# A change to a kernel

A Trainium2 kernel in raw Bass. Each change is traced through the code before it is run; then its result is given, and at the end why.

## The inputs

From the reference program:

~~~python
kernel_name = 'mk_sandwich_d1_jaxref_r8_2bfc5d'
~~~

The reference program's inputs, by name, type and shape:

~~~text
L0_attn_x: float32 [8, 512, 128]
L0_attn_wq: float32 [1, 128, 128]
L0_attn_wk: float32 [1, 128, 128]
L0_attn_wv: float32 [1, 128, 128]
L0_attn_wo: float32 [1, 128, 128]
L0_ffn_g1: float32 [128]
L0_ffn_g2: float32 [128]
L0_ffn_w_down: float32 [128, 64]
L0_ffn_wq: float32 [64, 64]
L0_ffn_wk: float32 [64, 64]
L0_ffn_wv: float32 [64, 64]
L0_ffn_w_up: float32 [64, 128]
L0_ffn_router_w: float32 [128, 8]
L0_ffn_w1: float32 [8, 128, 256]
L0_ffn_w2: float32 [8, 256, 128]
L0_ffn_w3: float32 [8, 128, 256]
~~~

## The kernel

This version passes the check below. Parts that the changes do not touch are left out, as marked.

~~~python
from contextlib import ExitStack
import concourse.bass as bass
from concourse import mybir
F32 = mybir.dt.float32
U32 = mybir.dt.uint32
BF16 = mybir.dt.bfloat16
ACT = mybir.ActivationFunctionType
ALU = mybir.AluOpType
AX = mybir.AxisListType.X
P = 128
NB = 8
T = 512
NT = T // P
D = 128
L = 64
H = 16
HD = L // H
R = 4
G = H // R
SLOTS = 8
NE = 8
F = 256
FH = F // P
EPS = 1e-5
SCALE_A = 1.0 / D
SCALE_B = HD ** -0.5
A_BLOCKS = (((0, 0), (1, 0), (2, 0), (3, 0)), ((1, 1), (2, 1), (3, 1), (3, 3)), ((2, 2), (3, 2)))
PV_STEPS = ("m_pv0", "m_pv1", "f_pv2", "f_pv3")
O_STEPS = ("m_o0", "f_o1", "f_o2", "f_o3")
MAX_JOBS = [(3, r, 1) for r in range(R)] + [(2, r, 1) for r in range(R)] + [(1, 0, 2), (1, 2, 2), (0, 0, R)]
PT_AT = {0: 0, 1: 512, 3: 896}
EXPS = R + 1
ORDER = {
# ... lines 34 to 59 left out
FILL_ORDER = {
# ... lines 61 to 72 left out
SECOND_ORDER = {
# ... lines 74 to 88 left out
LEAD_ORDER = {
# ... lines 90 to 111 left out
TRAIL_ORDER = {
    "PE": """
        m_x1_0 f_pv2 m_shift0 m_x1_1 m_x1_2 m_e00 m_e01 f_o1 m_x1_3 m_e02 m_x1_4 m_e03 m_x1_5 f_pv3 m_x1_6
        m_e04 m_x1_7 m_x1_8 m_x1_9 m_x1_10 m_x2_0 p_hT m_x2_1 m_shift1 m_x2_2 p_cT f_o2 m_e10 m_x2_3 p_qkv0
        f_o3 m_e11 m_x2_4 p_qkv1 m_e12 m_x2_5 f_oT m_x2_6 m_e13 m_x2_7 m_x2_8 f_up m_pv0 m_x2_9 m_x2_10
        m_x3_0 m_e14 m_shift2 m_x3_1 m_e20 m_x3_2 m_e21 m_x3_3 m_e22 m_x3_4 m_x3_5 f_tT m_e23 m_x3_6 p_k0
        m_x3_7 p_k1 f_logits m_e24 m_x3_8 m_pv1 m_o0 m_x3_9 p_q0 m_x3_10 p_q1 m_shift3 f_rank m_e30 p_x0
        p_x1 p_x2 p_x3 m_e31 p_x4 p_x5 p_x6 m_e32 p_x7 m_e33 p_x8 p_x9 m_e34 p_x10""",
    "ACT": """
        f_pv2 m_e00 m_e01 m_e02 m_e03 f_pv3 p_keep p_hT m_e04 p_cT m_e10 p_qkv0 m_e11 p_qkv1 f_oT f_sq m_e12
        m_pv0 m_e13 m_e14 m_e20 m_e21 p_slot0 f_tT p_slot1 m_e22 m_e23 p_slot2 m_pv1 p_q0 f_exp p_q1 m_e24
        m_e30 m_e31 m_e32 m_e33 m_e34""",
    "DVE": """
        m_cut0 m_x1_0 p_rnorm m_shift0 m_x1_1 m_x1_2 m_x1_3 m_x1_4 p_stats m_x1_5 f_o1 p_norm m_x1_6 m_x1_7
        p_ms m_x1_8 m_x1_9 m_x1_10 m_cut1 m_x2_0 m_shift1 m_x2_1 f_o2 m_x2_2 f_o3 m_x2_3 m_x2_4 m_x2_5
        m_x2_6 m_x2_7 f_up m_x2_8 m_x2_9 m_x2_10 m_cut2 m_x3_0 f_ms m_shift2 m_x3_1 p_rope p_cut m_x3_2
        m_x3_3 m_x3_4 m_x3_5 p_k0 p_k1 m_x3_6 f_logits m_x3_7 f_route0 f_route1 m_x3_8 f_route2 f_route3
        m_o0 m_x3_9 m_x3_10 m_cut3 m_shift3 f_at f_rank p_x0 p_x1 p_x2 p_x3 p_x4 f_count p_x5 p_x6 p_x7 p_x8
        p_x9 p_x10""",
    "POOL": """
        p_x1 p_rstd p_rs p_rope p_cut f_rs f_t0 p_slots f_t1 f_send0 f_send1 f_send2 f_send3 f_send4 f_send5
        f_send6 f_send7""",
    "SP": """
        p_rows""",
}
DRAIN_ORDER = {
    "PE": """
        m_x1_0 f_pv2 m_shift0 m_x1_1 m_x1_2 m_e00 m_e01 f_o1 m_x1_3 m_e02 m_x1_4 m_e03 m_x1_5 f_pv3 m_x1_6
        m_e04 m_x1_7 m_x1_8 m_x1_9 m_x1_10 m_x2_0 m_x2_1 m_shift1 m_x2_2 f_o2 m_e10 m_x2_3 f_o3 m_e11 m_x2_4
        m_e12 m_x2_5 f_oT m_x2_6 m_e13 m_x2_7 m_x2_8 f_up m_pv0 m_x2_9 m_x2_10 m_x3_0 m_e14 m_shift2 m_x3_1
        m_e20 m_x3_2 m_e21 m_x3_3 m_e22 m_x3_4 m_x3_5 f_tT m_e23 m_x3_6 m_x3_7 f_logits m_e24 m_x3_8 m_pv1
        m_o0 m_x3_9 m_x3_10 m_shift3 f_rank m_e30 m_e31 m_e32 m_e33 m_e34""",
    "ACT": """
        f_pv2 m_e00 m_e01 m_e02 m_e03 f_pv3 m_e04 m_e10 m_e11 f_oT f_sq m_e12 m_pv0 m_e13 m_e14 m_e20 m_e21
        f_tT m_e22 m_e23 m_pv1 f_exp m_e24 m_e30 m_e31 m_e32 m_e33 m_e34""",
    "DVE": """
        m_cut0 m_x1_0 m_shift0 m_x1_1 m_x1_2 plan0 m_x1_3 m_x1_4 m_x1_5 f_o1 m_x1_6 m_x1_7 m_x1_8 m_x1_9 m_x1_10
        m_cut1 m_x2_0 m_shift1 m_x2_1 f_o2 m_x2_2 f_o3 m_x2_3 m_x2_4 plan1 plan2 m_x2_5 m_x2_6 m_x2_7 f_up m_x2_8 m_x2_9
        m_x2_10 m_cut2 m_x3_0 f_ms m_shift2 m_x3_1 m_x3_2 m_x3_3 m_x3_4 m_x3_5 m_x3_6 f_logits m_x3_7
        f_route0 f_route1 m_x3_8 f_route2 f_route3 m_o0 m_x3_9 m_x3_10 m_cut3 m_shift3 f_at f_rank f_count""",
    "POOL": """
        f_rs f_t0 f_t1 f_send0 f_send1 f_send2 f_send3 f_send4 f_send5 f_send6 f_send7""",
    "SP": """
        """,
}
LAST_ORDER = {
    "PE": """
        tile f_pv2 tile f_o1 f_pv3 tile f_o2 f_o3 tile f_oT tile f_up tile tile tile f_tT tile f_logits
        tile tile f_rank tile tile tile tile plan tile tile tile tile tile tile tile tile tile""",
    "ACT": """
        tile f_pv2 tile f_pv3 tile tile f_oT tile tile f_sq tile tile f_tT tile tile tile f_exp
        tile tile tile tile tile tile tile tile tile tile tile tile tile""",
    "DVE": """
        tile plan3 tile f_o1 tile f_o2 f_o3 tile tile f_up tile f_ms tile tile tile f_logits f_route0 tile
        f_route1 f_route2 f_route3 f_at f_rank plan4 tile plan5 tile tile tile plan6 tile tile tile tile
        tile tile tile tile tile tile""",
    "POOL": """
        tile tile tile tile tile tile f_rs f_t0 f_t1 tile tile tile tile f_send0 f_send1 f_send2 tile f_send3 f_send4
        tile f_send5 f_send6 tile f_send7 tile tile tile tile tile tile tile tile tile tile tile tile""",
    "SP": """
        """,
}
LISTS = {"a": FILL_ORDER, "ap": SECOND_ORDER, "apm": LEAD_ORDER, "pmf": TRAIL_ORDER, "mf": DRAIN_ORDER, "f": LAST_ORDER}
def steps(stages, engine):
    return [s for s in LISTS.get(stages, ORDER)[engine].split() if s[0] in stages or s[:4] in ("warm", "tile", "plan")]
def is_max(job):
    return job[1:3] == "_x"
def max_name(g, n):
    return f"m_x{g}_{n}" if g else f"p_x{n}"
def jobs(stages):
    return [s for s in steps(stages, "PE") if "_e" not in s and s[:4] not in ("warm", "tile", "plan")]
NTOK = NB * T
TOP = 2
ROW = D + 2
REGION = NTOK + P
TILES = (TOP * NTOK + NE * (P - 1)) // P
SPARE = TILES - TOP * NTOK // P
FULL = NTOK // P
BUFS = 8
E_CREDIT = BUFS
SOON = 4
EARLY = SOON * NE - (NE - 1)
LATE = TILES - EARLY
POWS = 5
PADS_AT = 21
GROUPS = {0: EARLY, EARLY: 24, EARLY + 24: LATE - 24}
EARLY_PAD, LATE_PAD = -(-EARLY // 4) * 4, -(-LATE // 4) * 4
DIFF_AT, SEL_AT, PLACE_AT, ROUTE_OPS = 12, 13, 21, 23
CREDIT = 1
N_FIRST, N_SECOND, N_CONSTS, N_WEIGHTS, N_FILLS = 4, 6, 13, 2 + NE, 6
ROUND = float(1 << 23)
FINAL_AT = [41 + 5 * b for b in range(NB - 1)]
LOAD_AT, SUM_AT, STATS_AT, MEAN_AT, POW_AT, CENTRE_AT, OUT_AT, STORE_AT = 3, 1, 2, 3, 3, 4, 9, 20
def tiles_before_end_of(b):
    return EARLY + NE if b < SOON - 1 else NE * (b + 1) + NE - 1
def due(n, lag):
    b = (n - lag - FINAL_AT[0]) // 5
    return b if 0 <= b < NB - 1 and FINAL_AT[b] + lag == n else None
def left(lag):
    return [b for b in range(NB) if b == NB - 1 or FINAL_AT[b] + lag > TILES]
KZ_WORDS = 2 * G * R * T // 2
KZ_FIRST = KZ_WORDS // 4
class Tile:
    def __init__(self, u, c):
        self.u, self.c, self.n = u, c, BUFS * u + c
        self.buf, self.half, self.turn = c % BUFS, c % 2, u + c // BUFS
    def __add__(self, d):
        return Tile(self.u, self.c + d)
    def exists(self):
        return not isinstance(self.n, int) or 0 <= self.n < TILES
def tile_step(k, body, begin=lambda first, count: None):
    if k in GROUPS:
        begin(k, GROUPS[k])
    body(Tile(0, k - 2))
class Batch:
    def __init__(self, n, parity):
        self.n, self.parity, self.now = n, parity, n + 1
class Rings:
    def __init__(self, full, free, order, before):
        self.full, self.free, self.before = full, free, before
        self.order = ([j for j in order if is_max(j)], [j for j in order if not is_max(j)])
    def index(self, job):
        ring = not is_max(job)
        return self.order[ring].index(job) + self.before[ring][1]
    def bank(self, job):
        return self.index(job) % 2 + (0 if is_max(job) else 2)
    def turns(self, job):
        return self.index(job) // 2
    def count(self, job):
        return self.turns_before(self.bank(job)) + self.turns(job) + 1
    def turns_before(self, bank):
        return self.before[bank // 2][0]
def wait(eng, sem, value):
    if not (isinstance(value, int) and value <= 0):
        eng.wait_ge(sem, value)
def program(nc, x, wq_a, wk_a, wv_a, wo_a, g1, g2, w_down, wq_b, wk_b, wv_b, w_up, router_w,
            w1, w2, w3, cos_a, sin_a, cos_b, sin_b, ident_f, future, future_t, first_slot, region_at,
            full_tiles, tile_numbers, up_to, result_at, before, padding, out):
    with ExitStack() as ctx:
        def sb(name, shape, dt=F32):
            return ctx.enter_context(nc.sbuf_tensor(name, shape, dt))
        def ps(name, shape, dt=F32):
            return ctx.enter_context(nc.psum_tensor(name, shape, dt))
        def sem(name):
            return ctx.enter_context(nc.semaphore(name))
        wqkv_a = sb("wqkv_a_sb", [P, 3 * D])
        wo_sb = sb("wo_sb", [P, D])
        wdown_sb = sb("wdown_sb", [P, L])
        wqkv_b = sb("wqkv_b_sb", [L, 3 * L])
        wup_sb = sb("wup_sb", [L, D])
        router_sb = sb("router_sb", [P, NE])
        g1_sb = sb("g1_sb", [P, 1])
        g2_sb = sb("g2_sb", [P, 1])
        cos_a_sb = sb("cos_a_sb", [P, NT, D])
        sin_a_sb = sb("sin_a_sb", [P, NT, D])
        cos_b_sb = sb("cos_b_sb", [P, 2, NT, L])
        sin_b_sb = sb("sin_b_sb", [P, 2, NT, L])
        idf = sb("idf", [P, P])
        idb = sb("idb", [P, P], BF16)
        future_sb = sb("future_sb", [P, R, P], BF16)
# ... lines 272 to 281 left out
        a_qkv = sb("a_qkv_sb", [P, NT, 3 * D])
        a_work = sb("a_work", [P, 2, NT * 2 * D])
        a_m1, a_m2 = (a_work[:, n, :].rearrange("p (t a d) -> p t a d", t=NT, a=2) for n in range(2))
        a_qT = sb("a_qT_sb", [P, T])
        a_kT = sb("a_kT_sb", [P, T])
# ... lines 287 to 290 left out
        a_ri = sb("a_ri", [P, NT])
        a_pT = a_work[:, :, :].rearrange("p n w -> p (n w)")[:, 0:3 * T].rearrange("p (n w) -> p n w", n=3)
        p_st = sb("p_st", [P, NT, 6])
        p_mv = sb("p_mv", [P, NT, 2])
        p_ve = sb("p_ve", [P, NT])
        p_rstd = sb("p_rstd", [P, NT])
        p_m1 = sb("p_m1", [P, NT])
        p_m2 = sb("p_m2", [P, NT])
        p_ms = sb("p_ms", [P, NT])
        p_rs = sb("p_rs", [P, NT])
        p_hT = sb("p_hT_sb", [P, T])
        p_cT = sb("p_cT_sb", [L, T])
        p_qk = sb("p_qk", [P, 2, NT, L])
        p_t1 = sb("p_t1", [P, 2, NT, L])
        h0 = p_t1[:, :, :, :].rearrange("p a t l -> p (a t l)").rearrange("p (t d) -> p t d", t=NT)
        p_t2 = sb("p_t2", [P, 2, NT, L])
        part1 = sb("part1", [P, 2, NT * H, HD], BF16)
        part2 = sb("part2", [P, 2, NT * H, HD], BF16)
        part3 = sb("part3", [P, 2, NT * H, HD], BF16)
        q_rows = sb("q_rows", [P, 2, NT, H, SLOTS, HD], BF16)
        k_rows = sb("k_rows", [P, NT, H, SLOTS, HD], BF16)
        k_all = sb("k_all", [P, G, T], BF16)
        kz = sb("kz", [P, 2, G, R, T], BF16)
        qT1 = sb("qT1", [P, 2, G, T], BF16)
        v_pad = sb("v_pad", [P, 2, NT, H, HD + 1])
        nmax = sb("nmax", [P, NT, H])
        qT2 = sb("qT2", [P, 2, T], BF16)
        pT = sb("pT", [P, 2, EXPS, 2 * T])
        oT_g = sb("oT_g", [P, 2, T])
        inv = sb("inv", [P, 2, NT, R])
        o_tok = sb("o_tok", [P, NT, L])
        oT_sb = sb("oT_sb", [L, T])
        m_sq = sb("m_sq", [P, NT])
        m_ms = sb("m_ms", [P, NT])
        m_rs = sb("m_rs", [P, NT])
        m_row = sb("m_row", [P, TOP, NT, ROW])
        m_tT = sb("m_tT", [P, T])
        slot_sb = sb("slot_sb", [P, NT, NE])
        region_sb = sb("region_sb", [P, NT, NE])
        before_sb = sb("before_sb", [P, P], BF16)
        ones = sb("ones", [P, P], BF16)
        result_sb = sb("result_sb", [P, TOP, NT])
        lgs = sb("lgs", [P, NT, NE])
        lg2 = sb("lg2", [P, NT, NE])
        e_tmp = sb("e_tmp", [P, NT, NE])
        top = sb("top", [P, NT, 5])
        hot = sb("hot", [P, TOP, NT, NE])
        sel = sb("sel", [P, NT, NE], BF16)
        sel_sum = sb("sel_sum", [P, NE])
        sel_before = sb("sel_before", [P, NT + 1, NE], BF16)
        totals = sb("totals", [P, NB + 1, NE])
        row_of = sb("row_of", [P, 2])
        place = sb("place", [P, NT, NE])
        place2 = sb("place2", [P, TOP, NT, NE])
        place_f = sb("place_f", [P, TOP, NT])
        place_u = sb("place_u", [P, TOP, NT], U32)
        def carve(tensor, shapes):
            views, at = [], 0
            for shape in shapes:
                size, names = 1, " ".join(f"d{n}" for n in range(len(shape)))
                for n in shape:
                    size *= n
                view = tensor[:, at:at + size]
                views.append(view.rearrange(f"p ({names}) -> p {names}",
                                            **{f"d{n}": v for n, v in enumerate(shape)}))
                at += -(-size // 4) * 4
            return views
        kz_words = kz[:, :, :, :, :].rearrange("p a g r t -> p a (g r t)").bitcast(F32)
        [w13] = carve(kz_words[:, 0, :], [[NE, 2 * F]])
        [w2_sb] = carve(a_p[:, :, :].rearrange("p t k -> p (t k)"), [[NE, FH, D]])
        x_rows, x_T, gate_col, pad_f, pad_uf, read_early, read_late = carve(
            a_qkv[:, :, :].rearrange("p t d -> p (t d)"),
            [[BUFS, ROW], [2, D], [BUFS], [NE], [NE], [2, EARLY_PAD], [2, LATE_PAD]])
        silu, hid, hid_T = carve(a_work[:, :, :].rearrange("p n w -> p (n w)"), [[2, F]] * 3)
        [y_rows] = carve(k_rows[:, :, :, :, :].rearrange("p t h s d -> p (t h s d)").bitcast(F32), [[BUFS, D]])
        [le] = carve(a_qT[:, :], [[NB, NE, NE]])
        up_to_sb, tiles_up, bound, lens, sums_at, ends, from_end, at_end = carve(
            a_kT[:, :], [[NE, NE], [(NB + 1) * NE], [(NB + 1) * NE], [NB * NE], [NB], [NB * NE + 1], [NB * NE + 2],
                         [NB * NE + 1]])
        change, parts_of, sums, tile_row, tile_at, tile_soon, whole, taken, within, shares = carve(
            a_xT[:, :], [[2, NB * NE + 1], [2, NB * NE + 1], [2], [1], [2], [2], [NE], [NE], [SOON * NE + 1],
                         [SOON * NE]])
        yin = [half.rearrange("p (n t d) -> p n t d", n=TOP, t=NT)
               for flat, count in ((kz_words[:, 1, :], 4),
                                   (q_rows[:, :, :, :, :, :].rearrange("p a t h s d -> p (a t h s d)").bitcast(F32), 2),
                                   (qT1[:, :, :, :].rearrange("p a g t -> p (a g t)").bitcast(F32), 2))
               for half in (flat[:, n * TOP * NT * D:(n + 1) * TOP * NT * D] for n in range(count))]
        pad_u, soon_u, early_u, late_u = (v.bitcast(U32) for v in (pad_uf, tile_soon, read_early, read_late))
        masks_in = pT[:, 0, 0, 0:3 * P].rearrange("p (n k) -> p n k", n=3)
        future_in, future_t_in, before_in = (masks_in[:, n, :] for n in range(3))
        dest = sb("dest", [P, BUFS], U32)
        token_rows = nc.dram_tensor("token_rows", (NE * REGION + SPARE * P, ROW), F32).ap()
        tile_table = nc.dram_tensor("tile_table", (2, EARLY), U32).ap()
        result_rows = nc.dram_tensor("result_rows", (TOP * NTOK + (NE + SPARE) * P, D), F32).ap()
        small = ps("small", [P, 4, T])
        wide = ps("wide", [P, 2, 2 * T])
        small_full = [sem(f"small_full{i}") for i in range(4)]
        small_free = [sem(f"small_free{i}") for i in range(4)]
        wide_full = [sem(f"wide_full{i}") for i in range(2)]
        wide_free = [sem(f"wide_free{i}") for i in range(2)]
        first_in = sem("first_in")
        second_in = sem("second_in")
        masks_done = sem("masks_done")
        consts_in = sem("consts_in")
        weights_in = sem("weights_in")
        fills = sem("fills")
        half_done = sem("half_done")
        x_first = sem("x_first")
        x_rest = sem("x_rest")
        names = ["a_stats", "a_var", "a_vareps", "a_rstd", "a_xn", "a_rope1_q", "a_rope1_k", "a_rope_q",
                 "a_rope_k", "a_nmax", "a_nbias",
                 "a_inv", "a_rstats", "a_rvar", "a_rvareps", "a_rrstd", "a_rn", "x1_ready",
                 "p_stats", "p_var", "p_vareps", "p_rstd", "p_h0", "p_kept", "p_w1", "p_w2", "p_ms", "p_rs",
                 "p_rope1", "p_rope", "p_part1", "p_rest1", "p_part2", "p_rest2", "p_part3", "p_rows", "p_qrows",
                 "sq_done", "m_ms", "m_rs", "m_t"]
        names += ["q_" + n for n in ("rope1", "rope", "part1", "rest1", "part2", "rest2", "part3")]
        S = {n: sem("s_" + n) for n in names}
        kz_in = sem("kz_in")
        route = sem("route")
        sent = sem("sent")
        tables_done = sem("tables_done")
        tiles_placed = sem("tiles_placed")
        tiles_read = sem("tiles_read")
        pads_done = sem("pads_done")
        spare_in = sem("spare_in")
        tables_in = sem("tables_in")
        pad_in = sem("pad_in")
        x_in = [sem(f"x_in{i}") for i in range(BUFS)]
        y_out = [sem(f"y_out{i}") for i in range(BUFS)]
        xT_full, xT_free, h_full, e_silu, hid_done, hT_full, hT_free, y_full, y_free, dest_done = (
            sem("e_" + n) for n in ("xT_full", "xT_free", "h_full", "silu", "hid_done", "hT_full", "hT_free",
                                    "y_full", "y_free", "dest_done"))
        yin_in = [sem(f"yin_in{i}") for i in range(NB)]
        pair_sum = sem("pair_sum")
        y_sum = sem("y_sum")
        soon_placed = sem("soon_placed")
        soon_out = sem("soon_out")
        soon_in = sem("soon_in")
        rows_at = sem("rows_at")
        cut = sem("cut")
        inv_done = sem("inv_done")
        filled = sem("filled")
        ones_set = sem("ones_set")
        top_exp = sem("top_exp")
# ... lines 435 to 443 left out
        FIRST = ("a", "ap", "apm", "apmf")
        LOOP = "apmf"
        LAST = ("pmf", "mf", "f")
        LOOPED = (len(FIRST), NB)
        def jobs_before(i):
            before = [j for k in range(i) for j in jobs((*FIRST, *[LOOP] * (NB - len(FIRST)), *LAST)[k])]
            maxima = sum(map(is_max, before))
            return [(n // 2, n % 2) for n in (maxima, len(before) - maxima)]
        def iterations(eng, body):
            def one(stages, i, parity, before):
                batch = {s: Batch(i - n, (parity - n) % 2) if s in stages else None for n, s in enumerate("apmf")}
                body(stages, batch["a"], batch["p"], batch["m"], batch["f"],
                     Rings(small_full, small_free, jobs(stages), before))
# ... lines 457 to 474 left out
        def wide_turns(m, w):
            return m.n * (G * EXPS // 2) + (w // 2 + CREDIT)
        def read_table(eng, table, first, count, top_value):
            return nc.values_load_multi_w_load_instructions(
                table[0:1, first:first + count], (eng.engine,), min_val=0, max_val=top_value,
                skip_runtime_bounds_check_because="the tables are built within these bounds")[1]
        def read_tiles(eng, kind, first, count, top_value):
            table, at = (early_u, first) if first < EARLY else (late_u, first - EARLY)
            return enumerate(read_table(eng, table[:, kind, :], at, count, top_value), first)
        def y_bank(tile):
            return wide[:, 1, T:T + D] if tile.n < EARLY else small[:, 2 + tile.half, 0:D]
        def first(batch):
            return isinstance(batch.n, int) and batch.n == 0
        def in_fill(batch):
            return isinstance(batch.n, int) and batch.n < 2
        def p_in_fill(batch):
            return isinstance(batch.n, int) and batch.n == 0
        def rotate_p(eng, ring, p, kinds, chain):
            if first(p):
                eng.wait_ge(fills, N_FILLS)
                eng.wait_ge(consts_in, 16 * N_CONSTS)
            for j in ("p_qkv0", "p_qkv1"):
                eng.wait_ge(small_free[ring.bank(j)], ring.count(j))
# ... lines 498 to 520 left out
        def rotate_a(eng, ring, a, kind):
            if first(a):
                eng.wait_ge(second_in, 16 * N_SECOND)
            for j in ("a_qkv2", "a_qkv3"):
                eng.wait_ge(small_free[ring.bank(j)], ring.count(j))
# ... lines 526 to 535 left out
        def held(eng, sem_, value):
            value = value if isinstance(value, int) else eng.compute_val(value)
            eng.wait_ge(half_done, 1)
            wait(eng, sem_, value)
        @block.sync
        def _(sp):
            def load_x(n, loaded):
                sp.dma_start(x1[:, n, :, :], x[n].rearrange("(t p) d -> p t d", p=P)).then_inc(loaded, 16)
# ... lines 544 to 563 left out
            def body(stages, a, p, m, f, ring):
                for step in steps(stages, "SP"):
                    if step == "p_rows":
                        if first(p):
                            sp.wait_ge(fills, N_FILLS)
                        c = sp.compute_val(ring.count("p_k1"))
                        sp.wait_ge(half_done, 1)
                        sp.wait_ge(small_free[ring.bank("p_k1")], c)
                        for r in range(R):
                            sp.dma_start(kz[32 * r:32 * r + 32, p.parity, :, r, :],
                                         k_all[32 * r:32 * r + 32, :, :]).then_inc(kz_in, 16)
# ... lines 575 to 591 left out
            def load_rows(tile):
                if tile.exists():
                    sp.wait_ge(xT_full, tile.n + (E_CREDIT + 1 - BUFS))
                    sp.wait_ge(dest_done, tile.n + (E_CREDIT + 1 - BUFS))
                    sp.dma_start(x_rows[:, tile.buf, :], token_rows[bass.ds(rows[tile.c], P), :])\
                        .then_inc(x_in[tile.buf], 16)
            def read_rows(first, count):
                rows.update(read_tiles(sp, 0, first, count, NE * REGION + (SPARE - 1) * P))
            def load_results(b, half):
                if half == 0:
                    for i in range(BUFS):
                        sp.wait_ge(y_out[i], 16 * len(range(i, tiles_before_end_of(b), BUFS)))
                part = slice(half * NT // 2, (half + 1) * NT // 2)
                for n in range(TOP):
                    at = n * NTOK + b * T
                    rows_ = result_rows[at:at + T, :].rearrange("(p t) d -> p t d", t=NT)
                    sp.dma_start(yin[b][:, n, part, :], rows_[:, part, :]).then_inc(yin_in[b], 16)
            def store(b, half):
                rows_ = out[b].rearrange("(t p) d -> p t d", p=P)
                part = slice(half * NT // 2, (half + 1) * NT // 2)
                sp.wait_ge(final_out, NT * b + (half + 1) * NT // 2)
                sp.dma_start(rows_[:, part, :], x1[:, b, part, :]).then_inc(out_done, 16)
            def batch_step(n):
                for half in range(2):
                    if due(n, STORE_AT + half) is not None:
                        store(due(n, STORE_AT + half), half)
                    if due(n, LOAD_AT + half) is not None:
                        load_results(due(n, LOAD_AT + half), half)
            def body_of_step(s):
                load_rows(s + 2)
                batch_step(s.n)
            def write_pads():
                sp.wait_ge(pads_done, 1)
                for e, row in enumerate(read_table(sp, pad_u, 0, NE, NE * REGION - P)):
                    sp.dma_start(token_rows[bass.ds(row, P), :], padding[e]).then_inc(pad_in, 16)
# ... lines 627 to 649 left out
        def _(pe):
            def keep_warm(count):
                for _ in range(count):
                    pe.matmul(wide[:, 1, T:2 * T], ones[:, :], ones[:, :].unsqueeze(1).to_broadcast([P, NT, P]),
                              start=True, stop=True)
            def take(ring, job, after=(), alone=False):
                need = {ring.bank(job): ring.turns(job)}
                for j in after:
                    need[ring.bank(j)] = max(need.get(ring.bank(j), 0), ring.turns(j) + 1)
                for bank, turns in need.items():
                    (held if alone else wait)(pe, small_free[bank], ring.turns_before(bank) + turns)
                return small[:, ring.bank(job), :]
            def full(ring, job, last):
                last.then_inc(small_full[ring.bank(job)], 1)
# ... lines 664 to 697 left out
            def transposes(ring, job, source, rows, ident, after=(), alone=False):
                bank = take(ring, job, after, alone)
                for t in range(NT):
                    last = pe.transpose(bank[0:rows, t * P:(t + 1) * P], source(t), ident)
                full(ring, job, last)
# ... lines 703 to 716 left out
            def body(stages, a, p, m, f, ring):
                for step in steps(stages, "PE"):
# ... lines 719 to 724 left out
                    elif step == "a_xT":
                        if first(a):
                            pe.wait_ge(first_in, 16 * N_FIRST)
                        pe.wait_ge(S["a_xn"], a.now)
                        transposes(ring, step, lambda t: a_xn[:, t, :], P, idf[:, :])
# ... lines 730 to 756 left out
                    elif step == "a_oT":
                        if first(a):
                            pe.wait_ge(second_in, 16 * N_SECOND)
                        bank = take(ring, step, ["a_p0", "a_p1", "a_p2"])
                        for k, (n, at) in enumerate(((0, 0), (1, 0), (2, 0), (1, 3 * P))):
# ... lines 762 to 771 left out
                    elif step == "p_hT":
                        if first(p):
                            pe.wait_ge(fills, N_FILLS)
                            pe.wait_ge(consts_in, 16 * N_CONSTS)
                        pe.wait_ge(S["p_h0"], p.now)
                        transposes(ring, step, lambda t: h0[:, t, :], P, idf[:, :])
# ... lines 778 to 834 left out
                    elif step == "f_tT":
                        pe.wait_ge(S["m_t"], TOP * f.n + 1)
                        transposes(ring, step, lambda t: m_row[:, 0, t, 0:D], P, idf[:, :])
                    elif step == "f_logits":
                        bank = take(ring, step, ["f_tT"])
# ... lines 840 to 858 left out
            def read_experts(first, count):
                if first == 0:
                    pe.wait_ge(soon_in, 16 * 2)
                    pe.wait_ge(weights_in, 16 * N_WEIGHTS)
                    for w in range(2):
                        pe.wait_ge(wide_free[w], CREDIT + NB * G * EXPS // 2)
                        pe.wait_ge(small_free[w], last_count[w])
                elif first == EARLY:
                    pe.wait_ge(tables_done, 1)
                experts.update(read_tiles(pe, 1, first, count, NE - 1))
            def turn_plan():
                for bank in (2, 3):
                    pe.wait_ge(small_free[bank], last_count[bank])
                pe.wait_ge(tiles_placed, 1)
                for n in range(2):
                    last = pe.transpose(small[0:1, 2, n * P:n * P + LATE], tile_at[0:LATE, n:n + 1], idf[0:LATE, 0:LATE])
                last.then_inc(tiles_read, 1)
            def turn_rows(tile):
                pe.wait_ge(x_in[tile.buf], 16 * (tile.turn + 1))
                pe.wait_ge(xT_free, tile.n + E_CREDIT)
                pe.transpose(wide[:, 0, T:T + P], x_rows[:, tile.buf, 0:D], idf[:, :]).then_inc(xT_full, 1)
            def hidden(tile):
                e = experts[tile.c]
                pe.wait_ge(xT_free, tile.n + (E_CREDIT + 1))
                pe.wait_ge(hid_done, tile.n + (E_CREDIT - 1))
                pe.matmul(wide[:, tile.half, 0:T], x_T[:, tile.half, :], w13[:, e, :],
                          start=True, stop=True).then_inc(h_full, 1)
            def turn_hidden(tile):
                pe.wait_ge(hid_done, tile.n + (E_CREDIT + 1))
                pe.wait_ge(hT_free, tile.n + (E_CREDIT - 1))
                for h in range(FH):
                    last = pe.transpose(small[:, tile.half, h * P:(h + 1) * P], hid[:, tile.half, h * P:(h + 1) * P],
                                        idf[:, :])
                last.then_inc(hT_full, 1)
            def down(tile):
                e = experts[tile.c]
                pe.wait_ge(hT_free, tile.n + (E_CREDIT + 1))
                pe.wait_ge(y_free, tile.n + E_CREDIT - (0 if tile.n < EARLY else 1))
                for h in range(FH):
                    last = pe.matmul(y_bank(tile), hid_T[:, tile.half, h * P:(h + 1) * P],
                                     w2_sb[:, e, h, :], start=(h == 0), stop=(h == FH - 1))
                last.then_inc(y_full, 1)
            def body_of_step(s):
                for part, tile in ((turn_rows, s + 2), (hidden, s + 1), (turn_hidden, s), (down, s + -1)):
                    if tile.exists():
                        part(tile)
# ... lines 905 to 910 left out
        def _(act):
            def evacuate(ring, job, out_, in_=None, scale=1.0):
                b = small[:, ring.bank(job), :]
                act.wait_ge(small_full[ring.bank(job)], ring.count(job))
                act.activation(out_, b if in_ is None else in_(b), ACT.Copy, scale=scale)\
                   .then_inc(small_free[ring.bank(job)], 1)
            def body(stages, a, p, m, f, ring):
                for step in steps(stages, "ACT"):
# ... lines 919 to 939 left out
                    elif step == "p_hT":
                        if first(p):
                            act.wait_ge(fills, N_FILLS)
                            act.wait_ge(consts_in, 16 * N_CONSTS)
                        evacuate(ring, step, p_hT[:, :], scale=g1_sb[:, 0:1])
                    elif step == "p_keep":
# ... lines 946 to 985 left out
                    elif step == "f_sq":
                        act.wait_ge(small_free[ring.bank("f_up")], ring.count("f_up"))
                        wait(act, sent, 16 * TOP * NT * f.n)
                        for t in range(NT):
                            last = act.activation(m_row[:, 0, t, 0:D], res[:, f.n, t, :], ACT.Square,
                                                  accum_out=m_sq[:, t:t + 1])
                        last.then_inc(S["sq_done"], 1)
# ... lines 993 to 999 left out
            def rows_turned(tile):
                act.wait_ge(xT_full, tile.n + (E_CREDIT + 1))
                act.wait_ge(h_full, tile.n + (E_CREDIT - 1))
                act.activation(x_T[:, tile.half, :], wide[:, 0, T:T + P], ACT.Copy, scale=g2_sb[:, 0:1])\
                   .then_inc(xT_free, 1)
            def silu_of(tile):
                act.wait_ge(h_full, tile.n + (E_CREDIT + 1))
                act.wait_ge(hid_done, tile.n + (E_CREDIT - 1))
                act.activation(silu[:, tile.half, :], wide[:, tile.half, 0:F], ACT.Silu).then_inc(e_silu, 1)
            def hidden_turned(tile):
                act.wait_ge(hT_full, tile.n + (E_CREDIT + 1))
                act.wait_ge(y_full, tile.n + (E_CREDIT - 1))
                act.activation(hid_T[:, tile.half, :], small[:, tile.half, 0:F], ACT.Copy).then_inc(hT_free, 1)
            def centre(b, t):
                if t == 0:
                    act.wait_ge(final_var, b + 1)
                nmean = (a_nb, p_m2)[b % 2]
                act.activation(yin[b][:, 1, t, :], yin[b][:, 0, t, :], ACT.Identity, bias=nmean[:, t:t + 1])\
                   .then_inc(final_centred, 1)
            def batch_step(n):
                for t in range(NT):
                    if due(n, CENTRE_AT + t) is not None:
                        centre(due(n, CENTRE_AT + t), t)
            def body_of_step(s):
                if (s + 2).exists():
                    rows_turned(s + 2)
                batch_step(s.n)
                for part, tile in ((silu_of, s + 1), (hidden_turned, s)):
                    if tile.exists():
                        part(tile)
# ... lines 1030 to 1032 left out
            act.activation(q_words, ones[:, 0:1].to_broadcast([P, 2 * NT * H * SLOTS * HD // 2]), ACT.Copy, scale=0.0)\
               .then_inc(fills, 1)
            iterations(act, body)
            for k in (*early, *range(EARLY, TILES + 3)):
# ... lines 1037 to 1042 left out
        def _(pool):
            def rsqrt(out_, in_, need, value, done):
                pool.wait_ge(need, value)
                pool.tensor_tensor(out_, in_, neg_half[:, :], ALU.pow).then_inc(done, 1)
            def clear_keys(lo, hi):
                words = kz[:, :, :, :, :].rearrange("p a g r t -> p (a g r t)").bitcast(F32)
                pool.memset(words[:, lo:hi], 0.0).then_inc(fills, 1)
            def body(stages, a, p, m, f, ring):
                for step in steps(stages, "POOL"):
# ... lines 1052 to 1086 left out
                    elif step[:3] == "f_t":
                        n = int(step[-1])
                        if n == 0:
                            pool.wait_ge(S["m_rs"], f.now)
                        pool.tensor_tensor(m_row[:, n, :, 0:D], res[:, f.n, :, :],
                                           m_rs[:, :].unsqueeze(2).to_broadcast([P, NT, D]),
                                           ALU.mult).then_inc(S["m_t"], 1)
                    elif step[:6] == "f_send":
# ... lines 1095 to 1098 left out
                        pool.indirect_dma_start(token_rows[:, :],
                                                bass.IndirectOffsetOnAxis(ap=place_u[:, n, t:t + 1], axis=0),
                                                m_row[:, n, t, :], None).then_inc(sent, 16)
                    else:
                        raise ValueError(step)
            def send_result(tile):
                if tile.exists():
                    held(pool, y_free, tile.n + (E_CREDIT + 1))
                    pool.indirect_dma_start(result_rows[:, :],
                                            bass.IndirectOffsetOnAxis(ap=dest[:, tile.buf:tile.buf + 1], axis=0),
                                            y_rows[:, tile.buf, :], None).then_inc(y_out[tile.buf], 16)
            def invert(b):
                ve, rstd = ((a_ve, a_rstd), (p_ve, p_rstd))[b % 2]
                pool.wait_ge(final_var, b + 1)
                if b >= 2:
                    pool.wait_ge(final_out, NT * (b - 1))
                pool.tensor_tensor(rstd[:, :], ve[:, :], neg_half[:, :], ALU.pow).then_inc(final_pow, 1)
            def body_of_step(s):
                send_result(s + -1)
                b = due(s.n, POW_AT)
                if b is not None and b < POWS:
                    invert(b)
            early = iter(range(EARLY))
            for s in (*wide_full, *wide_free):
                pool.sem_inc(s, CREDIT)
            for s in (xT_full, xT_free, h_full, e_silu, hid_done, hT_full, hT_free, y_full, y_free, dest_done):
                pool.sem_inc(s, E_CREDIT)
            pool.memset(neg_half[:, :], -0.5).then_inc(half_done, 1)
            clear_keys(0, KZ_FIRST)
            pool.wait_ge(half_done, 1)
            iterations(pool, body)
            for k in (*early, *range(EARLY, TILES + 3)):
                tile_step(k, body_of_step)
            for b in range(POWS, NB):
                invert(b)
        @block.vector
        def _(dve):
            def empty(ring, job, ins):
                ins.then_inc(small_free[ring.bank(job)], 1)
            def await_job(ring, job):
                dve.wait_ge(small_full[ring.bank(job)], ring.count(job))
                return small[:, ring.bank(job), :]
            def norm_stats(src, st, mv, ve, now, stats, var, vareps):
                for t in range(NT):
                    last = dve.bn_stats(st[:, t, :], src(t))
                last.then_inc(stats, 1)
                held(dve, stats, now)
                for t in range(NT):
                    last = dve.bn_aggr(mv[:, t, :], st[:, t, :])
                last.then_inc(var, 1)
                dve.wait_ge(var, now)
                dve.tensor_scalar(ve[:, :], mv[:, :, 1], EPS, None, ALU.add).then_inc(vareps, 1)
            def normalise(dst, src, mv, rstd, done):
                for t in range(NT):
                    last = dve.tensor_scalar(dst(t), src(t), mv[:, t, 0:1], rstd[:, t:t + 1],
                                             ALU.subtract, ALU.mult)
                last.then_inc(done, 1)
            def max_job(m, ring, g, n):
                job = max_name(g, n)
                tile, r0, heads = MAX_JOBS[n]
                bank = await_job(ring, job)
                ins = dve.tensor_reduce(nmax[:, tile, g * R + r0:g * R + r0 + heads],
                                        bank[:, 0:heads * (tile + 1) * P].rearrange("p (h k) -> p h k", h=heads),
                                        AX, ALU.max, negate=True)
                empty(ring, job, ins)
                if (g, n) == (0, len(MAX_JOBS) - 1):
                    dve.wait_ge(small_free[ring.bank(job)], ring.count(job))
            def masks():
                dve.wait_ge(first_in, 16 * N_FIRST)
                dve.wait_ge(second_in, 16 * N_SECOND)
                dve.tensor_copy(idb[:, :], idf[:, :])
                dve.tensor_copy(before_sb[:, :], before_in)
                dve.tensor_copy(future_sb[:, :, :], future_in.unsqueeze(1).to_broadcast([P, R, P]))
                dve.tensor_copy(future_T[:, :, :], future_t_in.unsqueeze(1).to_broadcast([P, 2, P]))\
                   .then_inc(masks_done, 1)
            def clear():
                dve.memset(ones[:, :], 1.0).then_inc(ones_set, 1)
                dve.memset(k_rows[:, :, :, :, :].rearrange("p t h s d -> p (t h s d)").bitcast(F32), 0.0).then_inc(filled, 1)
                dve.memset(v_pad[:, :, :, :, :].rearrange("p a t h c -> p (a t h c)"), 0.0).then_inc(filled, 1)
                dve.wait_ge(filled, 2)
                dve.memset(k_rows[:, :, :, 6, 0:2].rearrange("p t h c -> p (t h) c"), 1.0).then_inc(fills, 1)
                dve.memset(totals[:, 0, :], 0.0)
                dve.memset(sel_before[:, :, :], 0.0).then_inc(fills, 1)
                dve.memset(v_pad[:, :, :, :, HD].rearrange("p a t h -> p (a t h)"), 1.0).then_inc(fills, 1)
            def place_results():
                for n, t in [(n, t) for n in range(TOP) for t in range(NT)][::-1]:
                    last = dve.tensor_scalar(result_sb[:, n, t:t + 1], result_sb[:, 0, 0:1], float(NT),
                                             float(n * NTOK + t), ALU.mult, ALU.add)
                last.then_inc(rows_at, 1)
            routed = [0]
            def then(f, ins):
                routed[0] += 1
                ins.then_inc(route, 1)
                dve.wait_ge(route, ROUTE_OPS * f.n + routed[0])
            def find_top(f, n, scores, parts=range(5)):
                wide_of = lambda c: top[:, :, c:c + 1].to_broadcast([P, NT, NE])
                ops = (
                    lambda: dve.tensor_reduce(top[:, :, n], scores[:, :, :], AX, ALU.max),
                    lambda: dve.tensor_tensor(e_tmp[:, :, :], scores[:, :, :], wide_of(n), ALU.is_equal),
                    lambda: dve.tensor_tensor(e_tmp[:, :, :], e_tmp[:, :, :], slot_sb[:, :, :], ALU.mult),
                    lambda: dve.tensor_reduce(top[:, :, 2], e_tmp[:, :, :], AX, ALU.max),
                    lambda: dve.tensor_tensor(hot[:, n, :, :], slot_sb[:, :, :], wide_of(2), ALU.is_equal))
                for k in parts:
                    then(f, ops[k]())
            def body(stages, a, p, m, f, ring):
                for step in steps(stages, "DVE"):
                    if step == "tile":
                        tile_step(next(early), body_of_step)
                    elif step[:4] == "plan":
                        plan(step)
                    elif step == "a_stats":
                        if first(a):
                            dve.wait_ge(x_first, 16)
                        else:
                            dve.wait_ge(x_rest, 16 * (NB - 1))
                        norm_stats(lambda t: x1[:, a.n, t, :], a_st, a_mv, a_ve, a.now,
                                   S["a_stats"], S["a_var"], S["a_vareps"])
                    elif step == "a_norm":
                        dve.wait_ge(S["a_rstd"], a.now)
                        normalise(lambda t: a_xn[:, t, :], lambda t: x1[:, a.n, t, :], a_mv, a_rstd, S["a_xn"])
                        if first(a):
                            masks()
                    elif step == "p_rope":
                        if p_in_fill(p):
                            rotate_p(dve, ring, p, slice(0, 1), "q_")
                    elif step == "p_cut":
                        if p_in_fill(p):
                            cut_p(dve, p, slice(0, 1), "q_")
                    elif step == "a_rope":
                        if in_fill(a):
                            rotate_a(dve, ring, a, "q")
                            rotate_a(dve, ring, a, "k")
                    elif step == "a_kT":
                        empty(ring, step, dve.tensor_copy(a_kT[:, :], await_job(ring, step)))
                    elif step[:3] == "a_s":
                        t = int(step[-1])
                        bank = await_job(ring, step)
                        dve.tensor_reduce(a_nm[:, t:t + 1], bank[:, 0:(t + 1) * P], AX, ALU.max, negate=True)\
                           .then_inc(S["a_nmax"], 1)
                        dve.wait_ge(S["a_nmax"], NT * a.n + t + 1)
                        dve.tensor_scalar(a_nb[:, t:t + 1], a_nm[:, t:t + 1], SCALE_A, None, ALU.mult)\
                           .then_inc(S["a_nbias"], 1)
                    elif step == "a_p1":
                        empty(ring, step, dve.tensor_copy(a_pT[:, 1, :], await_job(ring, step)))
                    elif step == "a_r":
                        dve.wait_ge(small_free[ring.bank("a_s3")], ring.count("a_s3"))
                        dve.reciprocal(a_ri[:, :], a_sum[:, :]).then_inc(S["a_inv"], 1)
                        bank = await_job(ring, "a_r")
                        dve.wait_ge(S["a_inv"], a.now)
                        ins = dve.tensor_tensor(a_xn[:, :, :], bank.rearrange("p (t d) -> p t d", t=NT),
                                                a_ri[:, :].unsqueeze(2).to_broadcast([P, NT, D]), ALU.mult)
                        empty(ring, "a_r", ins)
                    elif step == "a_rstat":
# ... lines 1252 to 1332 left out
                    elif step == "f_at":
                        wait(dve, sent, 16 * TOP * NT * f.n)
                        if first(f):
                            dve.wait_ge(consts_in, 16 * N_CONSTS)
                            dve.tensor_copy(row_of[:, 0:1], result_sb[:, 0, 0:1])
                            dve.tensor_scalar(row_of[:, 1:2], result_sb[:, 0, 0:1], float(EARLY), None, ALU.add)
                            place_results()
                            dve.wait_ge(rows_at, 1)
                        then(f, dve.tensor_copy(m_row[:, :, :, D], result_sb[:, :, :]))
                        then(f, dve.tensor_scalar(result_sb[:, :, :], result_sb[:, :, :], float(T), None, ALU.add))
                        dve.wait_ge(top_exp, f.now)
                        then(f, dve.tensor_scalar(top[:, :, 4], top[:, :, 3], 1.0, None, ALU.add))
                        then(f, dve.reciprocal(m_row[:, 0, :, D + 1], top[:, :, 4]))
                        then(f, dve.tensor_tensor(m_row[:, 1, :, D + 1], top[:, :, 3], m_row[:, 0, :, D + 1], ALU.mult))
                    elif step == "f_rank":
                        bank = await_job(ring, step)
# ... lines 1349 to 1367 left out
            def table(ins):
                count[0] += 1
                ins.then_inc(table_step, 1)
                dve.wait_ge(table_step, count[0])
            by_batch = lambda v: v.rearrange("p (b e) -> p b e", e=NE)
            def round_up(lo, hi):
                up = tiles_up[:, lo * NE:hi * NE]
                table(dve.tensor_scalar(up, totals[:, lo:hi, :].rearrange("p b e -> p (b e)"), (P - 1) / 2, 1.0 / P,
                                        ALU.add, ALU.mult))
                table(dve.tensor_scalar(up, up, ROUND, None, ALU.add))
                table(dve.tensor_scalar(up, up, ROUND, None, ALU.subtract))
            def limit(lo, hi, by, op):
                table(dve.tensor_tensor(by_batch(bound[:, lo * NE:hi * NE]), by_batch(tiles_up[:, lo * NE:hi * NE]),
                                        by.unsqueeze(1).to_broadcast([P, hi - lo, NE]), op))
            def place_ends(lo, hi):
                n = hi - lo
                table(dve.tensor_tensor(lens[:, lo * NE:hi * NE], bound[:, (lo + 1) * NE:(hi + 1) * NE],
                                        bound[:, lo * NE:hi * NE], ALU.subtract))
                table(dve.tensor_tensor(le[:, lo:hi, :, :],
                                        by_batch(lens[:, lo * NE:hi * NE]).unsqueeze(2).to_broadcast([P, n, NE, NE]),
                                        up_to_sb[:, :, :].unsqueeze(1).to_broadcast([P, n, NE, NE]), ALU.mult))
                at = by_batch(ends[:, 1 + lo * NE:1 + hi * NE])
                dve.tensor_reduce(sums_at[:, lo:hi], by_batch(bound[:, lo * NE:hi * NE]), AX, ALU.add)
                table(dve.tensor_reduce(at, le[:, lo:hi, :, :], AX, ALU.add))
                table(dve.tensor_tensor(at, at, sums_at[:, lo:hi].unsqueeze(2).to_broadcast([P, n, NE]), ALU.add))
# ... lines 1393 to 1406 left out
            def plan(part):
# ... lines 1408 to 1433 left out
                elif part == "plan4":
                    table(dve.tensor_tensor(pad_f[:, :], totals[:, NB, :], region_sb[:, 0, :], ALU.add))
                    dve.tensor_copy(pad_u[:, :], pad_f[:, :]).then_inc(pads_done, 1)
                    round_up(NB, NB + 1)
                    limit(NB, NB + 1, taken[:, :], ALU.max)
# ... lines 1439 to 1446 left out
            def take_dest(tile):
                dve.wait_ge(x_in[tile.buf], 16 * (tile.turn + 1))
                wait(dve, y_out[tile.buf], 16 * tile.turn)
                dve.tensor_copy(gate_col[:, tile.buf:tile.buf + 1], x_rows[:, tile.buf, D + 1:D + 2])
                dve.tensor_copy(dest[:, tile.buf:tile.buf + 1], x_rows[:, tile.buf, D:D + 1]).then_inc(dest_done, 1)
            def gated(tile):
                dve.wait_ge(e_silu, tile.n + (E_CREDIT + 1))
                dve.wait_ge(hT_full, tile.n + (E_CREDIT - 1))
                dve.tensor_tensor(hid[:, tile.half, :], silu[:, tile.half, :], wide[:, tile.half, F:2 * F], ALU.mult)\
                   .then_inc(hid_done, 1)
            def result(tile):
                dve.wait_ge(y_full, tile.n + (E_CREDIT + 1))
                dve.tensor_scalar(y_rows[:, tile.buf, :], y_bank(tile),
                                  gate_col[:, tile.buf:tile.buf + 1], None, ALU.mult).then_inc(y_free, 1)
            stats = ((a_st, a_mv, a_ve, a_rstd, a_nb), (p_st, p_mv, p_ve, p_rstd, p_m2))
            def add_pair(b):
                dve.wait_ge(yin_in[b], 16 * TOP * 2)
                dve.tensor_tensor(yin[b][:, 0, :, :], yin[b][:, 0, :, :], yin[b][:, 1, :, :], ALU.add).then_inc(pair_sum, 1)
            def add_kept(b):
                dve.wait_ge(pair_sum, b + 1)
                dve.tensor_tensor(yin[b][:, 0, :, :], yin[b][:, 0, :, :], res[:, b, :, :], ALU.add).then_inc(y_sum, 1)
            def take_stats(b):
                st = stats[b % 2][0]
                dve.wait_ge(y_sum, b + 1)
                for t in range(NT):
                    last = dve.bn_stats(st[:, t, :], yin[b][:, 0, t, :])
                last.then_inc(final_stats, 1)
            def mean_and_var(b):
                st, mv, ve, _, nmean = stats[b % 2]
                dve.wait_ge(final_stats, b + 1)
                for t in range(NT):
                    last = dve.bn_aggr(mv[:, t, :], st[:, t, :])
                last.then_inc(final_mean, 1)
                dve.wait_ge(final_mean, b + 1)
                dve.tensor_scalar(nmean[:, :], mv[:, :, 0], -1.0, None, ALU.mult)
                dve.tensor_scalar(ve[:, :], mv[:, :, 1], EPS, None, ALU.add).then_inc(final_var, 1)
            def finish(b):
                rstd = stats[b % 2][3]
                dve.wait_ge(final_pow, b + 1)
                for t in range(NT):
                    dve.wait_ge(final_centred, NT * b + t + 1)
                    dve.scalar_tensor_tensor(out=x1[:, b, t, :], in0=yin[b][:, 1, t, :], scalar=rstd[:, t:t + 1],
                                             in1=x1[:, b, t, :], op0=ALU.mult, op1=ALU.add).then_inc(final_out, 1)
            FINAL = ((add_pair, 0), (add_kept, SUM_AT), (take_stats, STATS_AT), (mean_and_var, MEAN_AT), (finish, OUT_AT))
            def batch_step(n):
                for part, lag in FINAL:
                    if due(n, lag) is not None:
                        part(due(n, lag))
            def body_of_step(s):
                if (s + 2).exists():
                    take_dest(s + 2)
                batch_step(s.n)
                for part, tile in ((gated, s + 1), (result, s + -1)):
                    if tile.exists():
                        part(tile)
# ... lines 1502 to 1514 left out
def tables():
    import numpy as np
    def by_tile(a):
        return np.ascontiguousarray(a.reshape(NT, P, -1).transpose(1, 0, 2))
# ... lines 1519 to 1529 left out
    cos_b = np.tile(np.repeat(cos, 2, 1), (1, H))
    sin_b = np.tile(np.stack([-sin, sin], -1).reshape(T, HD), (1, H))
# ... lines 1532 to 1535 left out
    e, tiles_ = np.arange(NE), np.ones((NT, 1))
    padding = np.zeros((NE + SPARE, P, ROW), f32)
    padding[:, :, D] = TOP * NTOK + np.arange((NE + SPARE) * P).reshape(NE + SPARE, P)
    result_at = (np.arange(TOP)[None, :, None] * NTOK + np.arange(NT)[None, None, :] * P
# ... lines 1540 to 1546 left out
INPUTS = ["L0_attn_x", "L0_attn_wq", "L0_attn_wk", "L0_attn_wv", "L0_attn_wo", "L0_ffn_g1", "L0_ffn_g2",
          "L0_ffn_w_down", "L0_ffn_wq", "L0_ffn_wk", "L0_ffn_wv", "L0_ffn_w_up", "L0_ffn_router_w",
          "L0_ffn_w1", "L0_ffn_w2", "L0_ffn_w3"]
def kernel(**inputs):
# ... lines 1551 to 1556 left out
    args = [nc.dram_tensor(n, a.shape, mybir.dt.from_np(a.dtype), kind="ExternalInput").ap()
            for n, a in arrays.items()]
    out = nc.dram_tensor("out", (NB, T, D), F32, kind="ExternalOutput").ap()
# ... lines 1560 to 1563 left out
~~~

## The check

Each version is built for the chip and then run in the instruction-level simulator with its race detector on. The run must end, and the outputs must be finite and agree with the reference within bounds. A version can fail by a data race, a semaphore race, a deadlock, NaN or inf, wrong values, a read of memory that it has not written, or a refusal by the build. The simulator fills memory that was never written with NaN and refuses most reads of bytes that still belong to an earlier tile. The race detector takes semaphore waits and drains, with what follows from them, as order. Queue order serves between TensorE's matmuls and transposes, except in the row-tile case below; on another engine it does not order a compute instruction's write after an earlier compute instruction's read, whatever the distance. It also counts as data races, when nothing orders them, two engines on one PSUM bank and 32-partition quadrant, reads included; two matmuls from different row tiles of one tiling mode into one bank and quadrant; and two Pool instructions in which different Q7 cores both read or both write the same 16 partitions, the cores being counted from each operand's start partition. A wait on an engine's compute instruction covers its earlier compute instructions. Most reads of SBUF or PSUM bytes last written under another tensor's name are refused, padding included.

## Change 1, to the kernel above

~~~diff
--- before.py
+++ after.py
@@ -182,7 +182,7 @@
     return [s for s in steps(stages, "PE") if "_e" not in s and s[:4] not in ("warm", "tile", "plan")]
 NTOK = NB * T
 TOP = 2
-ROW = D + 2
+ROW = D + 16
 REGION = NTOK + P
 TILES = (TOP * NTOK + NE * (P - 1)) // P
 SPARE = TILES - TOP * NTOK // P
@@ -358,10 +358,10 @@
         kz_words = kz[:, :, :, :, :].rearrange("p a g r t -> p a (g r t)").bitcast(F32)
         [w13] = carve(kz_words[:, 0, :], [[NE, 2 * F]])
         [w2_sb] = carve(a_p[:, :, :].rearrange("p t k -> p (t k)"), [[NE, FH, D]])
-        x_rows, x_T, gate_col, pad_f, pad_uf, read_early, read_late = carve(
+        x_rows, gate_col, pad_f, pad_uf, read_early, read_late = carve(
             a_qkv[:, :, :].rearrange("p t d -> p (t d)"),
-            [[BUFS, ROW], [2, D], [BUFS], [NE], [NE], [2, EARLY_PAD], [2, LATE_PAD]])
-        silu, hid, hid_T = carve(a_work[:, :, :].rearrange("p n w -> p (n w)"), [[2, F]] * 3)
+            [[BUFS, ROW], [BUFS], [NE], [NE], [2, EARLY_PAD], [2, LATE_PAD]])
+        silu, hid, hid_T, x_T = carve(a_work[:, :, :].rearrange("p n w -> p (n w)"), [[2, F]] * 3 + [[2, D]])
         [y_rows] = carve(k_rows[:, :, :, :, :].rearrange("p t h s d -> p (t h s d)").bitcast(F32), [[BUFS, D]])
         [le] = carve(a_qT[:, :], [[NB, NE, NE]])
         up_to_sb, tiles_up, bound, lens, sums_at, ends, from_end, at_end = carve(
~~~

### Trace

1. The hunks.
- Hunk 1: `ROW` goes from 130 to 144. It sets the shapes of `m_row`, `x_rows`, `token_rows` and `padding`, and the length of the DMAs in `f_send`, `load_rows` and `write_pads`.
- Hunk 2a: `x_T` leaves the carve of `a_qkv`; the later views move.
- Hunk 2b: `x_T` becomes a fourth view in the carve of `a_work`.
- No semaphore count and no PSUM bank changes.

2. Does the `a_qkv` carve fit? The tensor has NT × 3D = 1536 words a partition. EARLY = 4×8 − 7 = 25. TILES = (8192 + 1016)//128 = 71, LATE = 46, EARLY_PAD = 28, LATE_PAD = 48. The views are `x_rows` 0..1151, `gate_col` 1152..1159, `pad_f` 1160..1167, `pad_uf` 1168..1175, `read_early` 1176..1231 and `read_late` 1232..1327. The end, 1328, lies below 1536.

3. Does the `a_work` carve fit? The tensor has 2 × 1024 = 2048 words. `silu`, `hid` and `hid_T` take 512 each, up to 1536, and `x_T` takes 1536..1791. The views are disjoint and inside the tensor.

4. Is the new place of `x_T` ordered after stage a? Those words are part of `a_m2` (1024..2047), beyond `a_pT` (0..1535). The first write is `rows_turned` on ACT, for tile 0 behind `act.wait_ge(xT_full, 0 + 9)`. That count comes from the PE transpose in `turn_rows`. "tile" steps appear only in `LAST_ORDER`, three iterations after the last "a" stage. Part of `rotate_a` is left out, so the chain cannot be printed in full. The reader `hidden` waits on `xT_free` ≥ n + 9, which the write itself increments. For reuse, tile 2 writes half 0 behind `h_full` ≥ 2 + 7 = 9, the matmul of tile 0. Tile 70 needs 77, the matmul of tile 68. No fault shows here.

5. SBUF growth: `m_row` grows by 2 × 4 × 14 × 4 = 448 bytes a partition. The total cannot be formed from the printed lines.

6. Who writes each column of `m_row`, now [P, 2, 4, 144]?
- Columns 0..127: `m_row[:, 0, t, 0:D]` in `f_sq`, and `pool.tensor_tensor(m_row[:, n, :, 0:D], ...)` in `f_t0` and `f_t1`.
- Column 128: `dve.tensor_copy(m_row[:, :, :, D], result_sb[:, :, :])`.
- Column 129: `dve.reciprocal(m_row[:, 0, :, D + 1], ...)` and `dve.tensor_tensor(m_row[:, 1, :, D + 1], ...)`.
- Columns 130..143: no printed writer. `clear()` is printed whole and sets `ones`, `k_rows`, `v_pad`, `totals` and `sel_before`. The printed Pool preamble sets `neg_half` and `kz`, and the printed ACT fill sets `q_words`. `m_row` has its own `sb` allocation, so no other view fills it.
With ROW = 130 the three groups covered the row exactly; the diff adds no write for the 14 new columns.

7. Who reads them? `f_send` passes `m_row[:, n, t, :]` as the source of `pool.indirect_dma_start(token_rows[:, :], ...)`. The slice takes all 144 columns, 576 bytes a partition. The first send, batch f.n = 0, reads words 130..143 of its row, 56 bytes on each of 128 partitions that nothing wrote. All 8 sends of every batch do the same, through batch 7. No wait changes this; it holds on every schedule. Parts of `body` are left out, and no printed line shows a fill there.

8. What follows if that read only yields the NaN fill? The NaN lands in `token_rows` columns 130..143. `load_rows` copies whole rows into `x_rows[:, tile.buf, :]`, so NaN crosses two DMAs. The compute readers are `x_rows[:, tile.buf, 0:D]` in `turn_rows`, and `D + 1:D + 2` and `D:D + 1` in `take_dest`. None touches column 130 or above, so `out` would keep its values. The fault is therefore the read itself, not a wrong output.

9. The padding rows: `np.zeros((NE + SPARE, P, ROW), f32)` follows `ROW`, so `write_pads` writes all 144 columns with finite values, and source and destination shapes agree. Rows of `x_rows` start at multiples of 576 bytes, aligned for fp32.

10. The views shifted inside `a_qkv` keep their writers and readers: `take_dest` writes `gate_col` before `result` reads it, and `plan4` writes `pad_u` before `pads_done`. `x_rows` now extends over 1040..1151, still under the name `a_qkv_sb` and still guarded by `x_in`, `xT_full` and `dest_done`.

11. Weighing. The carves fit and the semaphore counts are unchanged. The one fault certain on every schedule is step 7: the first `f_send` reads 14 unwritten columns of `m_row`, well before any tile work. It could be reported as NaN on the way, or go unreported because no output depends on it. A race on the moved `x_T` would come later and nothing printed points to one. The forecast is a refused read of never-written memory at the first send.

Verdict before the run: it reads memory that it has not written, or goes out of bounds (chance of passing: 36 in 100).

### Result

The version read memory that it had not written, or went out of bounds.

~~~text
RuntimeError: Attempt to read data for sbuf tensor m_row (id: 72) accessed memory that's partially uninitialized
~~~

## Trying a fix

Step 7 found this fault: the message's `m_row` is the source of the first `f_send`, whose slice takes 144 columns, and "partially uninitialized" fits columns 130..143, unwritten since `ROW = D + 16`. A repair must fill them once before that send; `f_at` already writes the neighbouring columns first.

~~~diff
--- before.py
+++ after.py
@@ -1335,4 +1335,5 @@
                         if first(f):
                             dve.wait_ge(consts_in, 16 * N_CONSTS)
+                            dve.memset(m_row[:, :, :, D + 2:ROW].rearrange("p n t c -> p (n t) c"), 0.0)
                             dve.tensor_copy(row_of[:, 0:1], result_sb[:, 0, 0:1])
                             dve.tensor_scalar(row_of[:, 1:2], result_sb[:, 0, 0:1], float(EARLY), None, ALU.add)
~~~

The memset fills columns 130..143 in all 8 rows of each partition, and no later write touches them, so every send reads written bytes. It precedes the `route` increments of `f_at` on DVE; the left-out waits of `f_send` likely count those, which covers it. No semaphore count or space total changes. The remaining risk is a hidden fault of the moved `x_T` or the shifted `a_qkv` views, which looks small. Chance of passing: 90 in 100.

The patched version passed the check.

The run confirms that the fill closes the refused read and that the wider `ROW` and the moved `x_T` pass together; it was a simulator run, not one on a chip. The patch gives up no part of the change, but it only quiets the check: by the printed code no compute instruction reads the filled columns, so the results are the same with or without the fill. The try's "must fill" was too strong: transfers in `f_send` and `load_rows` cut to columns `0:D + 2` would also avoid the read, though that was not run. That the `route` increments cover the memset was a guess at the left-out waits of `f_send`; the clean run shows the order holds, not which wait gives it. A fill in `clear()`, earlier on DVE, is another likely place.

## Why change 1 failed

The check's rule decides: most reads of SBUF bytes that nothing has written fail, the source read of this DMA among them, whether or not an output depends on them. Before the change `ROW = D + 2` made the written columns the whole row, which protected the full-row slice in `f_send`. By the printed code only the checker objects: stale bytes would travel into `x_rows`, whose printed compute readers stop at column `D + 1`. The failing version was not run on a chip.

The trace in hindsight. The forecast was right, and steps 6 and 7 decided it; both hold when recounted. The result settles the doubts of steps 7 and 11: no left-out line fills those columns before the read, and the read is refused although no output depends on it. Steps 4 and 7 rested partly on left-out lines (`rotate_a`, `body`) and said so. The race on the moved `x_T` that steps 4 and 11 weighed did not show: the patched version keeps that carve unchanged and ran through the race detector.

To carry over. When a row constant such as `ROW` is widened for padding, list the columns written in every SBUF tile shaped by it and compare them with each instruction or DMA that reads the whole row, for example with `:`. Either the read leaves the new columns out, or they need a writer ordered before the first such read. Where that writer increments a counted semaphore, check that each wait on it, such as the one for `N_FILLS`, still cannot pass before the increments it relies on; raise the total where it could.
